# FAVOR attention stage: the projection's high/low split moved from GpSimd to ScalarE and VectorE, and the prologue of the first two batches reordered on GpSimd and ScalarE

A Trainium2 kernel in raw Bass, reviewed for correctness before it was run.

## The reference

~~~python
import numpy as np
import jax
import jax.numpy as jnp
def _softmax(x, axis=-1):
    return jax.nn.softmax(x, axis=axis)
def _gelu(x):
    return jax.nn.gelu(x, approximate=True)
def _silu(x):
    return jax.nn.silu(x)
def _sigmoid(x):
    return jax.nn.sigmoid(x)
def _layernorm(x, axis=-1, eps=1e-05):
    m = jnp.mean(x, axis=axis, keepdims=True)
    v = jnp.var(x, axis=axis, keepdims=True)
    return (x - m) / jnp.sqrt(v + eps)
def _scatter_add(tgt, idx, src, axis=0):
    return tgt.at[idx].add(src)
def _segment_sum(src, seg, n):
    return jax.ops.segment_sum(src, seg, n)
kernel_name = 'mk_macaron_d2_jaxref_r8_d034b1'
def setup_inputs(seed: int=0):
    np.random.seed(seed)
    _w = jnp.asarray
    def _L0_attn_setup():
        import jax, jax.numpy as jnp
        import numpy as np
        B, N, C = (4, 512, 128)
        H = 16
        D = C // H
        EPS = 1e-06
        def _feature_map(x):
            return jax.nn.elu(x) + 1.0
        key = jax.random.key(seed)
        k1, k2, k3, k4 = jax.random.split(key, 4)
        x = jax.random.normal(k1, (B, N, C), dtype=jnp.float32)
        Wqkv = jax.random.normal(k2, (3 * C, C), dtype=jnp.float32) * 0.02
        Wproj = jax.random.normal(k3, (C, C), dtype=jnp.float32) * 0.02
        bproj = jax.random.normal(k4, (C,), dtype=jnp.float32) * 0.02
        return {'x': x, 'Wqkv': Wqkv, 'Wproj': Wproj, 'bproj': bproj}
    _L0_attn_in = _L0_attn_setup()
    def _L0_ffn_setup():
        import jax, jax.numpy as jnp
        import numpy as np
        B, N, D = (4, 512, 128)
        E, S, F = (16, 64, 256)
        DO = 128
        EPS = 1e-05
        def _layernorm(x, g, b):
            mu = jnp.mean(x, axis=-1, keepdims=True)
            var = jnp.mean(jnp.square(x - mu), axis=-1, keepdims=True)
            return (x - mu) * jax.lax.rsqrt(var + EPS) * g + b
        key = jax.random.key(seed)
        ks = jax.random.split(key, 8)
        d = {'x': jax.random.normal(ks[0], (B, N, D), dtype=jnp.float32), 'norm_g': jnp.ones((D,), jnp.float32), 'norm_b': jnp.zeros((D,), jnp.float32), 'slot_g': jnp.ones((D,), jnp.float32), 'slot_b': jnp.zeros((D,), jnp.float32), 'scale': jnp.ones((1,), jnp.float32), 'slot_embeds': jax.random.normal(ks[1], (E, S, D), jnp.float32) / np.sqrt(D), 'Wg': jax.random.normal(ks[2], (E, D, F), jnp.float32) * np.sqrt(2.0 / (D + F)), 'bg': jnp.zeros((E, F), jnp.float32), 'Wu': jax.random.normal(ks[3], (E, D, F), jnp.float32) * np.sqrt(2.0 / (D + F)), 'bu': jnp.zeros((E, F), jnp.float32), 'Wd': jax.random.normal(ks[4], (E, F, DO), jnp.float32) * np.sqrt(2.0 / (F + DO)), 'bd': jnp.zeros((E, DO), jnp.float32)}
        return d
    _L0_ffn_in = _L0_ffn_setup()
    def _L1_attn_setup():
        import jax, jax.numpy as jnp
        import numpy as np
        import math
        EPS = 1e-06
        def favorplus_features(x, proj):
            xw = jnp.einsum('bhtd,hmd->bhtm', x, proj)
            xw = xw - jnp.max(xw, axis=-1, keepdims=True)
            x_norm_sq = jnp.sum(x * x, axis=-1, keepdims=True)
            return jnp.exp(xw) * jnp.exp(-0.5 * x_norm_sq) + EPS
        key = jax.random.key(seed)
        ks = jax.random.split(key, 6)
        B, T, d = (2, 512, 128)
        h, m = (16, 32)
        dk = d // h
        s = 1.0 / math.sqrt(d)
        return {'x': jax.random.normal(ks[0], (B, T, d), dtype=jnp.float32), 'Wq': jax.random.normal(ks[1], (d, d), dtype=jnp.float32) * s, 'Wk': jax.random.normal(ks[2], (d, d), dtype=jnp.float32) * s, 'Wv': jax.random.normal(ks[3], (d, d), dtype=jnp.float32) * s, 'Wo': jax.random.normal(ks[4], (d, d), dtype=jnp.float32) * s, 'bo': jnp.zeros((d,), dtype=jnp.float32), 'proj': jax.random.normal(ks[5], (h, m, dk), dtype=jnp.float32)}
    _L1_attn_in = _L1_attn_setup()
    def _L1_ffn_setup():
        import jax, jax.numpy as jnp
        import numpy as np
        D_IN, D_HID = (128, 512)
        def _ternary(key, shape):
            return jax.random.randint(key, shape, -1, 2).astype(jnp.float32)
        def _tlin(x, w, s):
            return jnp.einsum('bsi,oi->bso', x, w) * s
        key = jax.random.key(seed)
        ks = jax.random.split(key, 12)
        inv = lambda fan: 1.0 / np.sqrt(fan).astype(np.float32)
        return {'x': jax.random.normal(ks[0], (4, 256, D_IN), dtype=jnp.float32), 'w1_w': _ternary(ks[1], (D_HID, D_IN)), 'w1_s': jax.random.uniform(ks[2], (D_HID,), dtype=jnp.float32) * inv(D_IN), 'w2_w': _ternary(ks[3], (D_HID, D_IN)), 'w2_s': jax.random.uniform(ks[4], (D_HID,), dtype=jnp.float32) * inv(D_IN), 'h1_w': _ternary(ks[5], (D_HID, D_HID)), 'h1_s': jax.random.uniform(ks[6], (D_HID,), dtype=jnp.float32) * inv(D_HID), 'h2_w': _ternary(ks[7], (D_HID, D_HID)), 'h2_s': jax.random.uniform(ks[8], (D_HID,), dtype=jnp.float32) * inv(D_HID), 'w3_w': _ternary(ks[9], (D_IN, D_HID)), 'w3_s': jax.random.uniform(ks[10], (D_IN,), dtype=jnp.float32) * inv(D_HID)}
    _L1_ffn_in = _L1_ffn_setup()
    _d = {'L0_attn_x': _L0_attn_in['x'], 'L0_attn_Wqkv': _L0_attn_in['Wqkv'], 'L0_attn_Wproj': _L0_attn_in['Wproj'], 'L0_attn_bproj': _L0_attn_in['bproj'], 'L0_ffn_norm_g': _L0_ffn_in['norm_g'], 'L0_ffn_norm_b': _L0_ffn_in['norm_b'], 'L0_ffn_slot_g': _L0_ffn_in['slot_g'], 'L0_ffn_slot_b': _L0_ffn_in['slot_b'], 'L0_ffn_scale': _L0_ffn_in['scale'], 'L0_ffn_slot_embeds': _L0_ffn_in['slot_embeds'], 'L0_ffn_Wg': _L0_ffn_in['Wg'], 'L0_ffn_bg': _L0_ffn_in['bg'], 'L0_ffn_Wu': _L0_ffn_in['Wu'], 'L0_ffn_bu': _L0_ffn_in['bu'], 'L0_ffn_Wd': _L0_ffn_in['Wd'], 'L0_ffn_bd': _L0_ffn_in['bd'], 'L1_attn_Wq': _L1_attn_in['Wq'], 'L1_attn_Wk': _L1_attn_in['Wk'], 'L1_attn_Wv': _L1_attn_in['Wv'], 'L1_attn_Wo': _L1_attn_in['Wo'], 'L1_attn_bo': _L1_attn_in['bo'], 'L1_attn_proj': _L1_attn_in['proj'], 'L1_ffn_w1_w': _L1_ffn_in['w1_w'], 'L1_ffn_w1_s': _L1_ffn_in['w1_s'], 'L1_ffn_w2_w': _L1_ffn_in['w2_w'], 'L1_ffn_w2_s': _L1_ffn_in['w2_s'], 'L1_ffn_h1_w': _L1_ffn_in['h1_w'], 'L1_ffn_h1_s': _L1_ffn_in['h1_s'], 'L1_ffn_h2_w': _L1_ffn_in['h2_w'], 'L1_ffn_h2_s': _L1_ffn_in['h2_s'], 'L1_ffn_w3_w': _L1_ffn_in['w3_w'], 'L1_ffn_w3_s': _L1_ffn_in['w3_s']}
    _x0 = _d['L0_attn_x']
    _d['L0_attn_x'] = jax.random.normal(jax.random.fold_in(jax.random.key(seed), 1), (8, 256, 128), dtype=_x0.dtype)
    del _x0
    return _d
def reference(L0_attn_x, L0_attn_Wqkv, L0_attn_Wproj, L0_attn_bproj, L0_ffn_norm_g, L0_ffn_norm_b, L0_ffn_slot_g, L0_ffn_slot_b, L0_ffn_scale, L0_ffn_slot_embeds, L0_ffn_Wg, L0_ffn_bg, L0_ffn_Wu, L0_ffn_bu, L0_ffn_Wd, L0_ffn_bd, L1_attn_Wq, L1_attn_Wk, L1_attn_Wv, L1_attn_Wo, L1_attn_bo, L1_attn_proj, L1_ffn_w1_w, L1_ffn_w1_s, L1_ffn_w2_w, L1_ffn_w2_s, L1_ffn_h1_w, L1_ffn_h1_s, L1_ffn_h2_w, L1_ffn_h2_s, L1_ffn_w3_w, L1_ffn_w3_s):
    def _L0_attn_ref(x, Wqkv, Wproj, bproj):
        import jax, jax.numpy as jnp
        import numpy as np
        B, N, C = (4, 512, 128)
        H = 16
        D = C // H
        EPS = 1e-06
        def _feature_map(x):
            return jax.nn.elu(x) + 1.0
        b, n, c = x.shape
        qkv = jnp.einsum('bnc,fc->bnf', x, Wqkv).reshape(b, n, 3, H, D)
        qkv = jnp.transpose(qkv, (2, 0, 3, 1, 4))
        q, k, v = (qkv[0], qkv[1], qkv[2])
        q = _feature_map(q)
        k = _feature_map(k)
        kv = jnp.einsum('bhnd,bhne->bhde', k, v)
        k_sum = k.sum(axis=2)
        z = 1.0 / (jnp.einsum('bhnd,bhd->bhn', q, k_sum)[..., None] + EPS)
        out = jnp.einsum('bhnd,bhde->bhne', q, kv) * z
        out = jnp.transpose(out, (0, 2, 1, 3)).reshape(b, n, c)
        out = jnp.einsum('bnc,oc->bno', out, Wproj) + bproj
        return out
    def _L0_ffn_ref(x, norm_g, norm_b, slot_g, slot_b, scale, slot_embeds, Wg, bg, Wu, bu, Wd, bd):
        import jax, jax.numpy as jnp
        import numpy as np
        B, N, D = (4, 512, 128)
        E, S, F = (16, 64, 256)
        DO = 128
        EPS = 1e-05
        def _layernorm(x, g, b):
            mu = jnp.mean(x, axis=-1, keepdims=True)
            var = jnp.mean(jnp.square(x - mu), axis=-1, keepdims=True)
            return (x - mu) * jax.lax.rsqrt(var + EPS) * g + b
        x = _layernorm(x, norm_g, norm_b)
        se = _layernorm(slot_embeds, slot_g, slot_b) * scale
        logits = jnp.einsum('bnd,esd->bnes', x, se)
        dispatch = jax.nn.softmax(logits, axis=1)
        combine = jax.nn.softmax(logits.reshape(x.shape[0], x.shape[1], -1), axis=-1)
        slots = jnp.einsum('bnd,bnes->besd', x, dispatch)
        gate = jax.nn.gelu(jnp.einsum('besd,edf->besf', slots, Wg) + bg[None, :, None, :], approximate=False)
        up = jnp.einsum('besd,edf->besf', slots, Wu) + bu[None, :, None, :]
        eout = jnp.einsum('besf,efo->beso', gate * up, Wd) + bd[None, :, None, :]
        eout = eout.reshape(eout.shape[0], -1, eout.shape[-1])
        return jnp.einsum('bns,bso->bno', combine, eout)
    def _L1_attn_ref(x, Wq, Wk, Wv, Wo, bo, proj):
        import jax, jax.numpy as jnp
        import numpy as np
        import math
        EPS = 1e-06
        def favorplus_features(x, proj):
            xw = jnp.einsum('bhtd,hmd->bhtm', x, proj)
            xw = xw - jnp.max(xw, axis=-1, keepdims=True)
            x_norm_sq = jnp.sum(x * x, axis=-1, keepdims=True)
            return jnp.exp(xw) * jnp.exp(-0.5 * x_norm_sq) + EPS
        B, T, d = x.shape
        h, m, dk = proj.shape
        def heads(W):
            y = jnp.einsum('btd,ed->bte', x, W)
            return y.reshape(B, T, h, dk).transpose(0, 2, 1, 3)
        Q = heads(Wq) / math.sqrt(dk)
        K = heads(Wk) / math.sqrt(dk)
        V = heads(Wv)
        inv_sqrt_m = 1.0 / math.sqrt(m)
        phiQ = favorplus_features(Q, proj) * inv_sqrt_m
        phiK = favorplus_features(K, proj) * inv_sqrt_m
        KV = jnp.einsum('bhtm,bhtd->bhmd', phiK, V)
        Ksum = jnp.sum(phiK, axis=2)
        num = jnp.einsum('bhtm,bhmd->bhtd', phiQ, KV)
        den = jnp.einsum('bhtm,bhm->bht', phiQ, Ksum)[..., None] + EPS
        out_heads = num / den
        merged = out_heads.transpose(0, 2, 1, 3).reshape(B, T, d)
        return jnp.einsum('btd,ed->bte', merged, Wo) + bo
    def _L1_ffn_ref(x, w1_w, w1_s, w2_w, w2_s, h1_w, h1_s, h2_w, h2_s, w3_w, w3_s):
        import jax, jax.numpy as jnp
        import numpy as np
        D_IN, D_HID = (128, 512)
        def _ternary(key, shape):
            return jax.random.randint(key, shape, -1, 2).astype(jnp.float32)
        def _tlin(x, w, s):
            return jnp.einsum('bsi,oi->bso', x, w) * s
        h = jax.nn.silu(_tlin(x, w1_w, w1_s)) * _tlin(x, w2_w, w2_s)
        h = jax.nn.gelu(_tlin(h, h1_w, h1_s), approximate=False)
        h = jax.nn.gelu(_tlin(h, h2_w, h2_s), approximate=False)
        return _tlin(h, w3_w, w3_s)
    x = L0_attn_x
    x = x + 0.5 * _L0_ffn_ref(_layernorm(x, axis=-1), L0_ffn_norm_g, L0_ffn_norm_b, L0_ffn_slot_g, L0_ffn_slot_b, L0_ffn_scale, L0_ffn_slot_embeds, L0_ffn_Wg, L0_ffn_bg, L0_ffn_Wu, L0_ffn_bu, L0_ffn_Wd, L0_ffn_bd)
    x = x + _L0_attn_ref(_layernorm(x, axis=-1), L0_attn_Wqkv, L0_attn_Wproj, L0_attn_bproj)
    x = x + 0.5 * _L0_ffn_ref(_layernorm(x, axis=-1), L0_ffn_norm_g, L0_ffn_norm_b, L0_ffn_slot_g, L0_ffn_slot_b, L0_ffn_scale, L0_ffn_slot_embeds, L0_ffn_Wg, L0_ffn_bg, L0_ffn_Wu, L0_ffn_bu, L0_ffn_Wd, L0_ffn_bd)
    x = x + 0.5 * _L1_ffn_ref(_layernorm(x, axis=-1), L1_ffn_w1_w, L1_ffn_w1_s, L1_ffn_w2_w, L1_ffn_w2_s, L1_ffn_h1_w, L1_ffn_h1_s, L1_ffn_h2_w, L1_ffn_h2_s, L1_ffn_w3_w, L1_ffn_w3_s)
    x = x + _L1_attn_ref(_layernorm(x, axis=-1), L1_attn_Wq, L1_attn_Wk, L1_attn_Wv, L1_attn_Wo, L1_attn_bo, L1_attn_proj)
    x = x + 0.5 * _L1_ffn_ref(_layernorm(x, axis=-1), L1_ffn_w1_w, L1_ffn_w1_s, L1_ffn_w2_w, L1_ffn_w2_s, L1_ffn_h1_w, L1_ffn_h1_s, L1_ffn_h2_w, L1_ffn_h2_s, L1_ffn_w3_w, L1_ffn_w3_s)
    return x
_drawn_inputs = setup_inputs
def setup_inputs(seed=0):
    import zlib
    import numpy as np
    out = dict(_drawn_inputs(seed))
    spreads = {'L0_ffn_norm_g': (1.0, 0.2),
     'L0_ffn_norm_b': (0.0, 0.1),
     'L0_ffn_slot_g': (1.0, 0.2),
     'L0_ffn_slot_b': (0.0, 0.1),
     'L0_ffn_bg': (0.0, 0.1),
     'L0_ffn_bu': (0.0, 0.1),
     'L0_ffn_bd': (0.0, 0.1),
     'L1_attn_bo': (0.0, 0.1)}
    factors = {}
    for name, (base, spread) in spreads.items():
        noise = np.random.default_rng([zlib.crc32(name.encode()), seed]).standard_normal(out[name].shape)
        drawn = base * np.exp(spread * noise) if base else spread * noise
        out[name] = jnp.asarray(drawn.astype(out[name].dtype))
    for name, factor in factors.items():
        out[name] = (out[name] * factor).astype(out[name].dtype)
    return out
~~~

## The kernel before

This version passed the check below.

Parts that the change does not touch are left out, as marked.

~~~python
from contextlib import ExitStack
import concourse.bass as bass
import concourse.mybir as mybir
import numpy as np
ALU = mybir.AluOpType
ACT = mybir.ActivationFunctionType
F32 = mybir.dt.float32
F32R = mybir.dt.float32r
AX_X = mybir.AxisListType.X
P = 128
BATCHES, SEQ, D = 8, 256, 128
TILES = BATCHES * SEQ // P
PER = SEQ // P
EXPERTS, SLOTS, FE = 16, 64, 256
NSLOT = EXPERTS * SLOTS
ST = NSLOT // P
OW = D + 2
HEADS, HD = 16, 8
FEAT = 32
HF = HEADS * FEAT
FG = HF // P
VA = P // FEAT * HD + P // FEAT
NORMS = SEQ + FG * VA
HID = 512
HK = HID // P
CHUNK = 512
CHUNKS = BATCHES * SEQ // CHUNK
LN_EPS = 1e-5
ATT_EPS = 1e-6
QK_SCALE = HD ** -0.5
LN_STEPS = {"m": 11, "a": 4}
MOE_TOTALS = dict(
# ... lines 33 to 40 left out
FFN_TOTALS = dict(
# ... lines 42 to 44 left out
TOTALS = {"m0": MOE_TOTALS, "m1": MOE_TOTALS, "f0": FFN_TOTALS, "f1": FFN_TOTALS}
def as32(ap):
    return ap.bitcast(F32)
def build(nc, ins, out, stages=("m0", "la", "m1", "f0", "fa", "f1")):
    ffns = [st for st in stages if st in ("f0", "f1")]
    before = dict(zip(stages, ("init",) + tuple(stages[:-1])))
    with ExitStack() as ctx:
        def sb(name, shape, dtype=F32, scope=ctx):
            return scope.enter_context(nc.sbuf_tensor(name, shape, dtype))
        sems = {}
        def sem(name):
# ... lines 56 to 58 left out
            if name not in sems:
                sems[name] = ctx.enter_context(nc.semaphore(name))
# ... lines 61 to 191 left out
        ps = ctx.enter_context(nc.psum_tensor("ps", [P, 8, 512], F32))
# ... lines 193 to 212 left out
        def _(sp):
# ... lines 214 to 256 left out
            for c in range(CHUNKS):
                sp.wait_ge(sem(f"{last}_x"), 2 * c + 2)
                sp.dma_start(view[:, 4 * c:4 * c + 4, :], x[:, 4 * c:4 * c + 4, :]).then_inc(sem("stored"), 16)
            sp.wait_ge(sem("stored"), 16 * CHUNKS)
        @block.gpsimd
        def _(pool):
# ... lines 263 to 265 left out
            def slot_scale():
                pool.wait_ge(sem("se_moments"), ST)
                go = Steps("se_scale")
                pool.tensor_scalar(se_r[:, 0, :], se_stat[:, :, 7], LN_EPS, None, ALU.add).then_inc(go.sem, go.step())
                pool.wait_ge(go.sem, go.n)
                pool.tensor_tensor(se_r[:, 1, :], se_r[:, 0, :], half_power[:, 0:ST], ALU.pow).then_inc(go.sem, go.step())
            def norm(st, b, p):
                moe_ln = st[0] == "m"
                key = "m" if moe_ln else "a"
                pool.wait_ge(*reached(f"{before[st]}_x", b + 1, pool))
                go = Steps(f"{st}_pool", b * LN_STEPS[key])
                var = moments[:, batch(b), 1]
# ... lines 278 to 283 left out
                if moe_ln:
                    pool.tensor_tensor(r[:, 4:6], scale, scale, ALU.mult).then_inc(go.sem, go.step())
                    pool.wait_ge(go.sem, plain(pool, go.n))
                    pool.tensor_tensor(r[:, 0:2], r[:, 4:6], var, ALU.mult).then_inc(go.sem, go.step())
                    pool.wait_ge(go.sem, plain(pool, go.n))
                    pool.tensor_scalar(r[:, 4:6], r[:, 0:2], LN_EPS, None, ALU.add).then_inc(go.sem, go.step())
                    pool.wait_ge(go.sem, plain(pool, go.n))
                    pool.tensor_tensor(r[:, 0:2], r[:, 4:6], half_power[:, 0:2], ALU.pow).then_inc(go.sem, go.step())
                    pool.wait_ge(go.sem, plain(pool, go.n))
                    pool.tensor_tensor(r[:, 6:8], r[:, 0:2], scale, ALU.mult).then_inc(go.sem, go.step())
                    pool.wait_ge(go.sem, plain(pool, go.n))
                    scale = r[:, 6:8]
                if due(b - 1):
                    pool.wait_ge(*reached(f"{st}_turned", b - 1, pool))
                if isinstance(b, int) and b == 0 and before[st] != "init":
                    pool.wait_ge(*reached(f"{before[st]}_turned", BATCHES, pool))
                pool.tensor_tensor(z_in[:, p], x[:, batch(b), :],
                                          moments[:, batch(b), 0:1].broadcast_to([P, PER, D]), ALU.subtract).then_inc(go.sem, go.step())
                pool.wait_ge(go.sem, plain(pool, go.n))
                pool.tensor_tensor(z_in[:, p], z_in[:, p], scale.unsqueeze(2).broadcast_to([P, PER, D]), ALU.mult).then_inc(go.sem, go.step())
                if moe_ln:
                    pool.wait_ge(go.sem, plain(pool, go.n))
                    pool.tensor_tensor(z_in[:, p], z_in[:, p],
                                              affine[:, 0:1, :].broadcast_to([P, PER, D]), ALU.mult).then_inc(go.sem, go.step())
                    pool.wait_ge(go.sem, plain(pool, go.n))
                    pool.tensor_tensor(z_in[:, p], z_in[:, p],
                                              affine[:, 1:2, :].broadcast_to([P, PER, D]), ALU.add).then_inc(go.sem, go.step())
            def moe_pool(st):
# ... lines 312 to 316 left out
                def slot_shifts(b, p):
# ... lines 318 to 320 left out
                    go = Steps(f"{st}_shift", b * 3)
                    pool.tensor_tensor(shift_s[:, p], negmax_s[:, p, :], lnz_s[:, p, :], ALU.subtract).then_inc(go.sem, go.step())
                    pool.wait_ge(go.sem, plain(pool, go.n))
                    pool.tensor_copy(shift_hi[:, p], shift_s[:, p]).then_inc(go.sem, go.step())
                    pool.wait_ge(go.sem, plain(pool, go.n))
                    pool.tensor_tensor(shift_lo[:, p], shift_s[:, p], as32(shift_hi[:, p]), ALU.subtract).then_inc(go.sem, go.step())
                norm(st, 0, 0)
                if st == "m0":
# ... lines 329 to 340 left out
                step(0, 0, 0)
                looped(pool, step, 1, BATCHES - 3)
                step(BATCHES - 3, 2, 1)
                step(BATCHES - 2, 3, 0, False)
                def low_weights(e, p):
                    pool.wait_ge(*reached(f"{st}_whi", e + 1, pool))
                    pool.tensor_tensor(wx_lo[:, p, :], wx[:, p, 0:2 * FE], as32(wx_hi[:, p, :]), ALU.subtract).then_inc(sem(f"{st}_wlo"), 1)
                def low_slots(e, t, p):
                    src = expert_io[:, t + 1, p * CHUNK:p * CHUNK + CHUNK] if isinstance(t, int) else \
                        expert_io[:, bass.ds(t + 1, 1), p * CHUNK:p * CHUNK + CHUNK].rearrange("p a n -> p (a n)")
                    pool.wait_ge(*reached(f"{st}_eshi", e + 1, pool))
                    pool.tensor_tensor(es_lo[:, p, :], src, as32(es_hi[:, p, :]), ALU.subtract).then_inc(sem(f"{st}_eslo"), 1)
                low_weights(0, 0)
                low_weights(1, 1)
                low_slots(0, 0, 0)
                low_slots(1, 0, 1)
                with pool.Fori(1, ST) as t:
                    for p in range(2):
                        low_weights(t * 2 + p, p)
                        low_slots(t * 2 + p, t, p)
            def favor_pool(st):
                def low(b, p):
                    pool.wait_ge(*reached(f"{st}_qkthi", b + 1, pool))
                    pool.wait_ge(*reached(f"{st}_qkt", b + 1, pool))
                    pool.tensor_tensor(fa_qkt_lo[:, p], fa_qkt[:, p], as32(fa_qkt_hi[:, p]), ALU.subtract).then_inc(sem(f"{st}_qktlo"), 1)
                def step(b, j, p, ahead=True):
                    if ahead:
                        norm(st, b + 2, p)
                    low(b + 1, 1 - p)
                norm(st, 0, 0)
                if before[st] != "init":
                    pool.wait_ge(sem(f"{before[st]}_x"), BATCHES)
                pool.wait_ge(sem("ld_w"), 16 * 12)
                pool.tensor_scalar(proj_hi[:], proj_bd[:], 1.0, None, ALU.mult).then_inc(sem("proj_split"), 1)
                pool.wait_ge(sem("proj_split"), 1)
                pool.tensor_tensor(proj_lo[:], proj_bd[:], as32(proj_hi[:]), ALU.subtract).then_inc(sem("proj_split"), 1)
                low(0, 0)
                norm(st, 1, 1)
                step(0, 0, 0)
                looped(pool, step, 1, BATCHES - 3)
                step(BATCHES - 3, 2, 1)
                step(BATCHES - 2, 3, 0, False)
            for st in stages:
                if st[0] == "m":
                    pool.wait_ge(sem("ld_affine"), 16)
                    moe_pool(st)
                elif st in ("f0", "f1"):
                    for b in range(BATCHES):
                        if b == 4 and st == ffns[0]:
                            if before[st] != "init":
                                pool.wait_ge(sem(f"{before[st]}_x"), BATCHES)
                            pool.wait_ge(sem("ld_ffw"), 16)
                            for n, part in enumerate((slice(H1, H2), slice(H2, ffw.shape[1]))):
                                pool.tensor_scalar(ffw_hi[:, part], ffw[:, part], 1.0, None, ALU.mult).then_inc(sem("deep_w"), 1)
                                pool.wait_ge(sem("deep_w"), 2 * n + 1)
                                pool.tensor_tensor(ffw_lo[:, part], ffw[:, part], as32(ffw_hi[:, part]), ALU.subtract).then_inc(sem("deep_w"), 1)
                        norm(st, b, b % 2)
                elif st == "fa":
                    favor_pool(st)
                else:
                    all_batches(pool, lambda b, j, p: norm(st, b, p))
        @block.tensor
        def _(pe):
            def turn(dst, src):
                return pe.transpose(dst, src, ident[:])
            def three(dst, a_hi, a_lo, b_hi, b_lo, start, stop):
                pe.matmul(dst, a_hi, b_lo, start=start, stop=False, skip_group_check=True)
                pe.matmul(dst, a_lo, b_hi, start=False, stop=False, skip_group_check=True)
# ... lines 409 to 554 left out
            def linear_attention_tensor(st):
                def tokens(b, p):
                    turn_batch(st, b, p, 4 * p + 2)
                def first(b, p):
                    B = 4 * p
# ... lines 560 to 573 left out
                def sums(b, p):
                    B = 4 * p
# ... lines 576 to 706 left out
            def favor_tensor(st):
                def tokens(b, p):
                    turn_batch(st, b, p, 1)
                def queries(b, p):
# ... lines 711 to 713 left out
                    mm.then_inc(sem(f"{st}_qktp"), 1)
                def values(b, p):
                    for i in range(PER):
                        mm = pe.matmul(ps[:, 3, i * P:i * P + P], fa_zt[:, p, i * P:i * P + P], fw[:, 2, :], start=True, stop=True)
# ... lines 718 to 746 left out
                            mm = turn(ps[:, i, g * P:g * P + P], fa_phi[:, p, i, g * P:g * P + P])
                        mm.then_inc(sem(f"{st}_phitp"), 1)
                    pe.wait_ge(*reached(f"{st}_kv", b + 1))
                    for i in range(PER):
                        pe.wait_ge(*reached(f"{st}_phit", b * 2 + (i + 1)))
                        for g in range(FG):
                            mm = pe.matmul(ps[:, 2, i * SEQ + g * VA:i * SEQ + g * VA + VA], fa_phit[:, p, i, g, :], fa_kv[:, p, g, :],
                                           start=True, stop=True)
                    mm.then_inc(sem(f"{st}_np"), 1)
                def outputs(b, p):
                    pe.wait_ge(*reached(f"{st}_o", b + 1))
                    for i in range(PER):
                        mm = turn(ps[:, 0, i * P:i * P + P], fa_o[:, p, i, :])
                    mm.then_inc(sem(f"{st}_otp"), 1)
                def project(b, p):
                    pe.wait_ge(*reached(f"{st}_ot", b + 1))
                    for i in range(PER):
                        mm = pe.matmul(ps[:, 0, SEQ + i * P:SEQ + i * P + P], fa_ot[:, p, i * P:i * P + P], fw[:, 3, :], start=True, stop=True)
                    mm.then_inc(sem(f"{st}_yp"), 1)
                def step(b, j, p, ahead=True, last=False):
                    if not last:
                        products(b + 1, 1 - p)
                    sums(b, p)
                    if ahead:
                        tokens(b + 2, p)
                        queries(b + 2, p)
                    outputs(b, p)
                    if ahead:
                        values(b + 2, p)
                    project(b, p)
                pe.wait_ge(sem("proj_split"), 2)
                tokens(0, 0)
                queries(0, 0)
                values(0, 0)
                products(0, 0)
                tokens(1, 1)
                queries(1, 1)
                values(1, 1)
                step(0, 0, 0)
                looped(pe, step, 1, BATCHES - 3)
                step(BATCHES - 3, 2, 1)
                step(BATCHES - 2, 3, 0, False)
                step(BATCHES - 1, 3, 1, False, True)
            pe.wait_ge(sem("ld_const"), 16)
            for st in stages:
                if before[st] != "init":
                    pe.wait_ge(sem(f"{before[st]}_x"), BATCHES)
                if st == "la" or before[st] == "init" and st != "m0":
                    pe.wait_ge(sem("ld_w"), 16 * 12)
                {"m": moe_tensor, "l": linear_attention_tensor, "f": ffn_tensor}[st[0]](st) if st != "fa" else favor_tensor(st)
        @block.scalar
        def _(act):
            def moe_scalar(st):
                def tokens(b, p):
                    act.wait_ge(*reached(f"{st}_turned", b + 1))
                    act.copy(zt_hi[:, p, :], ps[:, 4, 0:SEQ]).then_inc(sem(f"{st}_zthi"), 1)
                def copies(b, p, i):
                    if i == 0 and due(b - 1):
                        act.wait_ge(*reached(f"{st}_slots", b - 1))
                    act.wait_ge(*reached(f"{st}_rows", b * 2 + (i + 1)))
                    act.copy(logits[:, p, i, :], ps[:, 6 - 2 * i:8 - 2 * i, :].rearrange("p h n -> p (h n)"))\
                        .then_inc(sem(f"{st}_copied"), 1)
                def sums(b, p, ks):
                    for k in ks:
                        act.wait_ge(*reached(f"{st}_maxs", b * 4 + (k + 1)))
# ... lines 812 to 830 left out
                def slots_out(b, j, p):
                    act.wait_ge(*reached(f"{st}_slots", b + 1))
                    store_slots(act.copy, j, p, 0).then_inc(sem(f"{st}_slots_a"), 1)
                def weights_of(e, t, p):
                    act.wait_ge(*reached(f"{st}_wgu{p}", (t + 1) * 16))
                    if due(e * 2 - 2):
                        act.wait_ge(*reached(f"{st}_up", e * 2 - 2))
                    act.copy(wx_hi[:, p, :], wx[:, p, 0:2 * FE]).then_inc(sem(f"{st}_whi"), 1)
                def slots_of(e, t, p):
                    src = expert_io[:, t + 1, p * CHUNK:p * CHUNK + CHUNK] if isinstance(t, int) else \
                        expert_io[:, bass.ds(t + 1, 1), p * CHUNK:p * CHUNK + CHUNK].rearrange("p a n -> p (a n)")
                    act.copy(es_hi[:, p, :], src).then_inc(sem(f"{st}_eshi"), 1)
                act.preload_act_table_set("natural_log_exp_and_others")
                tokens(0, 0)
# ... lines 845 to 883 left out
                def expert(e, t, p, ahead=True):
                    gelus(e, p)
                    if ahead:
                        weights_of(e + 2, t + 1, p)
                        slots_of(e + 2, t + 1, p)
                act.wait_ge(sem("ld_w"), 16 * 12)
                act.wait_ge(*reached(f"{st}_slots_b", BATCHES))
                act.wait_ge(*reached(f"{st}_slots_a", BATCHES))
# ... lines 892 to 900 left out
                def stage(b, j, p):
                    if due((b - 1) * 2):
                        act.wait_ge(*reached(f"{st}_combined", (b - 1) * 2))
                    src = comb[:, b, 0:ST // 2, :] if isinstance(b, int) else comb[:, bass.ds(b, 1), 0:ST // 2, :].rearrange("p a t n -> p (a t) n")
                    act.copy(logits[:, p, 0, :].rearrange("p (t n) -> p t n", t=ST // 2), src).then_inc(sem(f"{st}_staged_a"), 1)
                all_batches(act, stage)
            def linear_attention_scalar(st):
                def first(b, p):
                    B = 4 * p
                    act.wait_ge(*reached(f"{st}_turned", b + 1))
                    act.copy(la_zt[:, p, :], ps[:, B + 2, 0:SEQ]).then_inc(sem(f"{st}_zt"), 1)
                    act.wait_ge(*reached(f"{st}_qkp", b + 1))
                    act.activation(la_exp[:, p, :], ps[:, B, :], ACT.Exp).then_inc(sem(f"{st}_exp"), 1)
                    act.activation(la_relu[:, p, :], ps[:, B, :], ACT.Relu).then_inc(sem(f"{st}_relu"), 1)
                    act.wait_ge(*reached(f"{st}_vp", b + 1))
                    act.copy(la_v[:, p, :, 0:D], ps[:, B + 1, 0:SEQ].rearrange("p (i d) -> p i d", i=PER)).then_inc(sem(f"{st}_v"), 1)
                def denominators(b, p):
                    act.wait_ge(*reached(f"{st}_op", b + 1))
# ... lines 919 to 926 left out
            def ffn_scalar(st):
                def tokens(c, q):
                    act.wait_ge(*reached(f"{st}_turned", 2 * c + 2))
                    act.copy(fz_hi[:, q, :], ps[:, 6 + q, :]).then_inc(sem(f"{st}_zthi"), 1)
                def silus(c, q, os):
                    for o in os:
# ... lines 933 to 940 left out
                def high(n):
                    c, o = n // HK, n % HK
                    act.wait_ge(*reached(f"{st}_mixed", n + 1))
                    act.copy(even_hi[:, c % 2, o, :], whole[:, o, :]).then_inc(sem(f"{st}_mixhi"), 1)
                def gelus(j, layer, q):
                    for o in range(HK):
# ... lines 947 to 956 left out
                if st == ffns[0]:
                    act.wait_ge(sem("ld_ffw"), 16)
                    for part in (slice(0, W12), slice(W12, H1)):
                        act.copy(ffw_hi[:, part], ffw[:, part]).then_inc(sem("first_w_hi"), 1)
                for j in range(CHUNKS // 2 + 1):
                    c = 2 * j
# ... lines 963 to 967 left out
                    if c < CHUNKS:
# ... lines 969 to 974 left out
                        if j == 0 and st == ffns[0]:
                            act.wait_ge(sem("deep_w"), 4)
                            act.wait_ge(sem("first_w_lo"), 2)
                            act.activation(ffw[:, W12:], as32(ffw_lo[:, W12:]), ACT.Abs, accum_out=low_sum[:, 0:1]).then_inc(sem("low_sum"), 1)
                        gelus(j, 1, 1)
                        gelus(j, 2, 0)
                        gelus(j, 2, 1)
            def favor_scalar(st):
                def tokens(b, p):
                    act.wait_ge(*reached(f"{st}_turned", b + 1))
                    act.copy(fa_zt[:, p, :], ps[:, 1, 0:SEQ]).then_inc(sem(f"{st}_zt"), 1)
                    act.wait_ge(*reached(f"{st}_qktp", b + 1))
                    act.mul(fa_qkt_hi[:, p], ps[:, 1, :], QK_SCALE).then_inc(sem(f"{st}_qkthi"), 1)
                    act.mul(fa_qkt[:, p], ps[:, 1, :], QK_SCALE).then_inc(sem(f"{st}_qkt"), 1)
                def values(b, p):
                    act.activation(fa_sq[:, p, :], ps[:, 1, :], ACT.Square, scale=QK_SCALE * 0.5 ** 0.5).then_inc(sem(f"{st}_sq"), 1)
                    act.wait_ge(*reached(f"{st}_vp", b + 1))
                    act.copy(fa_vaug[:, p, :, :, 0:VA - 4], ps[:, 3, 0:SEQ].rearrange("p (i g d) -> p i g d", i=PER, g=FG))\
                        .then_inc(sem(f"{st}_v"), 1)
                def exponentials(b, p, n):
                    act.wait_ge(*reached(f"{st}_sub", b * 4 + (2 * n + 2)))
                    phi = fa_phi[:, p, 2 - 2 * n:4 - 2 * n].rearrange("p a f -> p (a f)")
                    act.activation(phi, phi, ACT.Exp).then_inc(sem(f"{st}_exp"), 1)
                def turned(b, p):
                    for i in range(PER):
                        act.wait_ge(*reached(f"{st}_phitp", b * 2 + (i + 1)))
                        act.copy(fa_phit[:, p, i].rearrange("p g n -> p (g n)"), ps[:, i, :]).then_inc(sem(f"{st}_phit"), 1)
                def outputs(b, p):
                    act.wait_ge(*reached(f"{st}_otp", b + 1))
                    act.copy(fa_ot[:, p, :], ps[:, 0, 0:SEQ]).then_inc(sem(f"{st}_ot"), 1)
                def step(b, j, p, ahead=True, last=False):
                    turned(b, p)
                    if not last:
                        exponentials(b + 1, 1 - p, 0)
                    if ahead:
                        tokens(b + 2, p)
                    outputs(b, p)
                    if ahead:
                        values(b + 2, p)
                    if not last:
                        exponentials(b + 1, 1 - p, 1)
                act.wait_ge(*reached(f"{st}_vones", 1))
                tokens(0, 0)
                values(0, 0)
                exponentials(0, 0, 0)
                exponentials(0, 0, 1)
                tokens(1, 1)
                values(1, 1)
                step(0, 0, 0)
                looped(act, step, 1, BATCHES - 3)
                step(BATCHES - 3, 2, 1)
                step(BATCHES - 2, 3, 0, False)
                step(BATCHES - 1, 3, 1, False, True)
            for st in stages:
                if before[st] != "init":
                    act.wait_ge(sem(f"{before[st]}_x"), BATCHES)
                if before[st] == "init" and st != "m0":
                    act.wait_ge(sem("ld_w"), 16 * 12)
                {"m": moe_scalar, "l": linear_attention_scalar, "f": ffn_scalar}[st[0]](st) if st != "fa" else favor_scalar(st)
        @block.vector
        def _(dve):
            def after(st, b):
                go = Steps(f"{st}_mom", b * 4)
                if due(b):
                    dve.wait_ge(*reached(f"{st}_x", b, dve))
                for i in range(PER):
                    src = x[:, b * PER + i, :] if isinstance(b, int) else x[:, bass.ds(b * PER + i, 1), :].rearrange("p a d -> p (a d)")
                    dve.bn_stats(bn6[:, i, :], src).then_inc(go.sem, go.step())
                dve.wait_ge(go.sem, plain(dve, go.n))
                for i in range(PER):
                    dve.bn_aggr(fresh[:, i, :], bn6[:, i, :]).then_inc(go.sem, go.step())
                dve.wait_ge(go.sem, plain(dve, go.n))
                dve.tensor_copy(moments[:, batch(b), :], fresh[:]).then_inc(sem(f"{st}_x"), 1)
            def moments_of(bs):
                for b in bs:
                    if b % 4 == 0:
                        dve.wait_ge(sem(f"ld_x{b // 4}"), 16)
                    after("init", b)
            def moe_vector(st):
# ... lines 1054 to 1063 left out
                def max_s(b, p, ks):
                    for k in ks:
                        dve.wait_ge(*reached(f"{st}_columns", b * 4 + (k + 1)))
                        dve.tensor_reduce(negmax_s[:, p, 2 * k:2 * k + 2], ps[:, k, :].rearrange("p (t n) -> p t n", t=2),
                                          AX_X, ALU.max, negate=True).then_inc(sem(f"{st}_maxs"), 1)
                def subtract(b, p):
                    dve.wait_ge(*reached(f"{st}_spread", b + 1))
                    for i in range(PER):
# ... lines 1072 to 1076 left out
                def swapped_slots():
# ... lines 1078 to 1082 left out
                    for h in range(2):
                        dve.tensor_tensor(swapped[1][:, :, 1 - h, :], pairs[:, :, h, :],
                                          as32(swapped[0][:, :, 1 - h, :]), ALU.subtract).then_inc(sem("se_ready"), 1)
                    dve.wait_ge(sem("se_ready"), 6)
                tokens(0, 0)
# ... lines 1088 to 1128 left out
                def sum_columns(t):
                    block_t = expert_io[:, t, :] if isinstance(t, int) else expert_io[:, bass.ds(t, 1), :].rearrange("p a n -> p (a n)")
                    dve.tensor_copy(block_t.rearrange("p (b o) -> p b o", o=OW)[:, :, D:OW], two[:].rearrange("p (b o) -> p b o", o=2)).then_inc(sem(f"{st}_sums"), 1)
                dve.wait_ge(sem("ld_w"), 16 * 12)
                mix(0, 0)
                with dve.Fori(0, ST - 1) as t:
# ... lines 1135 to 1166 left out
            def linear_attention_vector(st):
# ... lines 1168 to 1172 left out
                def sums(b, p):
                    B = 4 * p
# ... lines 1175 to 1208 left out
            def ffn_vector(st):
                def tokens(c, q):
                    dve.wait_ge(*reached(f"{st}_zthi", c + 1))
                    dve.tensor_tensor(fz_lo[:, q, :], ps[:, 6 + q, :], as32(fz_hi[:, q, :]), ALU.subtract).then_inc(sem(f"{st}_ztlo"), 1)
                def low(hi, lo, o):
                    dve.tensor_tensor(lo[:, o, :], whole[:, o, :], as32(hi[:, o, :]), ALU.subtract).then_inc(sem(f"{st}_lo"), 1)
                def mixes(c, q, os):
                    for o in os:
# ... lines 1217 to 1222 left out
                        dve.scalar_tensor_tensor(whole[:, o, :], ps[:, 2 * (o % 2) + 1, :], ffn_s[:, 1, o:o + 1], silu_out[:, o % 2, :],
                                                 ALU.mult, ALU.mult).then_inc(sem(f"{st}_mixed"), 1)
                        if n % (2 * HK) >= 1:
                            low_mixed(n - 1)
# ... lines 1227 to 1246 left out
                if st == ffns[0]:
                    for n, part in enumerate((slice(0, W12), slice(W12, H1))):
                        dve.wait_ge(sem("first_w_hi"), n + 1)
                        dve.tensor_tensor(ffw_lo[:, part], ffw[:, part], as32(ffw_hi[:, part]), ALU.subtract).then_inc(sem("first_w_lo"), 1)
                for j in range(CHUNKS // 2 + 1):
                    c = 2 * j
# ... lines 1253 to 1267 left out
                    if c < CHUNKS:
                        splits(j, 1, 1)
                        if j == 0 and st == ffns[0]:
                            dve.wait_ge(sem("low_turned"), 1)
                            dve.tensor_reduce(low_sum[0:1, 1:2], ps[0:1, 0, 0:P], AX_X, ALU.max).then_inc(sem("low_sum"), 1)
                            dve.wait_ge(sem("low_sum"), 2)
                            dve.tensor_scalar(split_w[:], low_sum[0:1, 1:2], 0.0, None, ALU.not_equal).then_inc(sem("low_known"), 1)
                        splits(j, 2, 0)
                        splits(j, 2, 1)
            def favor_vector(st):
# ... lines 1278 to 1284 left out
                def shifts(b, p):
# ... lines 1286 to 1289 left out
                    dve.tensor_tensor(cc[:, 1, :], ps[:, 3, NORMS:NORMS + 4 * HEADS], cc[:, 0, :], ALU.add).then_inc(go.sem, go.step())
                def subtract(b, p, n):
                    dve.wait_ge(*reached(f"{st}_maxs", b * 5 + 5))
                    for a in (2 - 2 * n, 3 - 2 * n):
                        dve.tensor_tensor(fa_phi[:, p, a, :].rearrange("p (h m) -> p h m", m=FEAT),
                                          ps[:, 4 + a, :].rearrange("p (h m) -> p h m", m=FEAT),
                                          fa_c[:, p, 1, a * HEADS:a * HEADS + HEADS].unsqueeze(2).broadcast_to([P, HEADS, FEAT]),
                                          ALU.subtract).then_inc(sem(f"{st}_sub"), 1)
                def guards(b, p):
                    for n in range(2):
                        dve.wait_ge(*reached(f"{st}_exp", b * 2 + (n + 1)))
                        phi = fa_phi[:, p, 2 - 2 * n:4 - 2 * n].rearrange("p a f -> p (a f)")
                        dve.tensor_scalar(phi, phi, ATT_EPS, None, ALU.add).then_inc(sem(f"{st}_phi"), 1)
                def sums(b, p):
                    dve.wait_ge(*reached(f"{st}_kvp", b + 1))
                    dve.tensor_tensor(fa_kv[:, p], ps[:, 3, SEQ:SEQ + FG * VA].rearrange("p (g v) -> p g v", g=FG),
                                      featmask[:].unsqueeze(1).broadcast_to([P, FG, VA]), ALU.mult).then_inc(sem(f"{st}_kv"), 1)
                def divide(b, p):
                    go = Steps(f"{st}_steps", b * 3)
                    dve.wait_ge(*reached(f"{st}_np", b + 1))
                    num = ps[:, 2, :].rearrange("p (i r) -> p i r", i=PER)[:, :, 0:FG * VA].rearrange("p i (g v) -> p i g v", g=FG)
                    den = fa_den[:, p, :].rearrange("p (i g h) -> p i g h", i=PER, g=FG)
                    dve.tensor_scalar(den, num[:, :, :, VA - 4:VA], ATT_EPS * FEAT, None, ALU.add).then_inc(go.sem, go.step())
                    dve.wait_ge(go.sem, go.n)
                    dve.reciprocal(fa_den[:, p, :], fa_den[:, p, :]).then_inc(go.sem, go.step())
                    dve.wait_ge(go.sem, go.n)
                    for i in range(PER):
                        last = dve.tensor_tensor(fa_o[:, p, i, :].rearrange("p (g h d) -> p g h d", g=FG, h=4),
                                                 num[:, i, :, 0:VA - 4].rearrange("p g (h d) -> p g h d", h=4),
                                                 den[:, i].unsqueeze(3).broadcast_to([P, FG, 4, HD]), ALU.mult)
                    last.then_inc(sem(f"{st}_o"), 1)
                def residual(b, p):
                    dve.wait_ge(*reached(f"{st}_yp", b + 1))
                    dve.tensor_tensor(fa_y[:, p], ps[:, 0, SEQ:2 * SEQ].rearrange("p (i d) -> p i d", i=PER),
                                      bo_bc[:].unsqueeze(1).broadcast_to([P, PER, D]), ALU.add).then_inc(sem(f"{st}_yout"), 1)
                    dve.wait_ge(*reached(f"{st}_yout", b + 1))
                    xb = x[:, batch(b), :]
                    go = Steps(f"{st}_steps", b * 3 + 2)
                    dve.tensor_tensor(xb, xb, fa_y[:, p], ALU.add).then_inc(go.sem, go.step())
                    dve.wait_ge(go.sem, plain(dve, go.n))
                    after(st, b)
                def step(b, j, p):
                    more = not (isinstance(b, int) and b == BATCHES - 1)
                    guards(b, p)
                    if more:
                        maxima(b + 1, 1 - p)
                    sums(b, p)
                    if more:
                        shifts(b + 1, 1 - p)
                        subtract(b + 1, 1 - p, 0)
                    divide(b, p)
                    if more:
                        subtract(b + 1, 1 - p, 1)
                    residual(b, p)
                dve.memset(fa_vaug[:, :, :, :, VA - 4:VA], 1.0).then_inc(sem(f"{st}_vones"), 1)
                maxima(0, 0)
                shifts(0, 0)
                subtract(0, 0, 0)
                subtract(0, 0, 1)
                all_batches(dve, step)
            dve.memset(two[:], 2.0).then_inc(sem("dve_two"), 1)
            dve.memset(guard[:], ATT_EPS).then_inc(sem("dve_two"), 1)
            dve.wait_ge(sem("ld_const"), 16)
            dve.tensor_copy(ident_r[:], ident[:]).then_inc(sem("dve_const"), 1)
            dve.wait_ge(sem("dve_const"), 1)
            moments_of((0, 1))
            if "m0" in stages:
                dve.wait_ge(sem("ld_se"), 32)
                go = Steps("se_steps")
                for k in range(2):
                    dve.tensor_tensor(cols[:, 3 + k:4 + k], cols[:, k:k + 1], cols[:, 2:3], ALU.mult).then_inc(go.sem, go.step())
                for t in range(ST):
                    dve.bn_stats(se_stat[:, t, 0:6], logits[:, 1, 0, t * D:t * D + D]).then_inc(go.sem, go.step())
                dve.wait_ge(go.sem, go.n)
                for t in range(ST):
                    dve.bn_aggr(se_stat[:, t, 6:8], se_stat[:, t, 0:6]).then_inc(sem("se_moments"), 1)
            moments_of((2, 3))
            if "m0" in stages:
                dve.wait_ge(sem("se_scale"), 2)
                dve.wait_ge(sem("se_moments"), ST)
                for t in range(ST):
                    row = logits[:, 1, 0, t * D:t * D + D]
                    dve.tensor_scalar(row, row, se_stat[:, t, 6:7], se_r[:, 1, t:t + 1], ALU.subtract, ALU.mult).then_inc(sem("se_norm"), 1)
                flat = logits[:, 0, 0, :]
                for k in range(2):
                    dve.wait_ge(sem("se_turned"), 4 * k + 4)
                    dve.tensor_scalar(flat[:, k * 512:k * 512 + 512], ps[:, k, :], cols[:, 3:4], cols[:, 4:5], ALU.mult, ALU.add).then_inc(go.sem, go.step())
                dve.wait_ge(go.sem, go.n)
                dve.tensor_copy(se_hi[:, 0, :], flat).then_inc(sem("se_ready"), 1)
                dve.wait_ge(sem("se_ready"), 1)
                dve.tensor_tensor(se_lo[:, 0, :], flat, as32(se_hi[:, 0, :]), ALU.subtract).then_inc(sem("se_ready"), 1)
            if stages[0] != "m0":
                moments_of((4, 5, 6, 7))
            for st in stages:
                if before[st] != "init":
                    dve.wait_ge(sem(f"{before[st]}_x"), BATCHES)
                if before[st] == "init" and st != "m0":
                    dve.wait_ge(sem("ld_w"), 16 * 12)
                if st == "f0":
                    dve.tensor_scalar(w3_s[:, 1:2], w3_s[:, 0:1], 0.5, None, ALU.mult).then_inc(sem("w3_half"), 1)
                {"m": moe_vector, "l": linear_attention_vector, "f": ffn_vector}[st[0]](st) if st != "fa" else favor_vector(st)
def arrange(a):
# ... lines 1392 to 1425 left out
def kernel(**inputs):
# ... lines 1427 to 1430 left out
    ins = {k[3:]: nc.dram_tensor(k, v.shape, F32, kind="ExternalInput").ap() for k, v in arrays.items()}
    out = nc.dram_tensor("out_0", (BATCHES * SEQ, D), F32, kind="ExternalOutput").ap()
# ... lines 1433 to 1436 left out
~~~

## The change

The change shortens the start-up of the `fa` stage. The split of `proj_bd` into `proj_hi` and `proj_lo` leaves GpSimd, so GpSimd can normalise batches 0 and 1 back to back. ScalarE now makes the high part and VectorE the low part, and TensorE waits for them only just before the first `products`. ScalarE also takes the tokens and values of batch 1 before the exponentials of batch 0, so the second batch's front end overlaps the first batch's softmax work.

~~~diff
--- before.py
+++ after.py
@@ -367,16 +367,10 @@
                     if ahead:
                         norm(st, b + 2, p)
                     low(b + 1, 1 - p)
                 norm(st, 0, 0)
-                if before[st] != "init":
-                    pool.wait_ge(sem(f"{before[st]}_x"), BATCHES)
-                pool.wait_ge(sem("ld_w"), 16 * 12)
-                pool.tensor_scalar(proj_hi[:], proj_bd[:], 1.0, None, ALU.mult).then_inc(sem("proj_split"), 1)
-                pool.wait_ge(sem("proj_split"), 1)
-                pool.tensor_tensor(proj_lo[:], proj_bd[:], as32(proj_hi[:]), ALU.subtract).then_inc(sem("proj_split"), 1)
+                norm(st, 1, 1)
                 low(0, 0)
-                norm(st, 1, 1)
                 step(0, 0, 0)
                 looped(pool, step, 1, BATCHES - 3)
                 step(BATCHES - 3, 2, 1)
                 step(BATCHES - 2, 3, 0, False)
@@ -773,12 +767,12 @@
                     outputs(b, p)
                     if ahead:
                         values(b + 2, p)
                     project(b, p)
-                pe.wait_ge(sem("proj_split"), 2)
                 tokens(0, 0)
                 queries(0, 0)
                 values(0, 0)
+                pe.wait_ge(sem("proj_lo"), 1)
                 products(0, 0)
                 tokens(1, 1)
                 queries(1, 1)
                 values(1, 1)
@@ -1013,14 +1007,15 @@
                         values(b + 2, p)
                     if not last:
                         exponentials(b + 1, 1 - p, 1)
                 act.wait_ge(*reached(f"{st}_vones", 1))
+                act.copy(proj_hi[:], proj_bd[:]).then_inc(sem("proj_hi"), 1)
                 tokens(0, 0)
                 values(0, 0)
+                tokens(1, 1)
+                values(1, 1)
                 exponentials(0, 0, 0)
                 exponentials(0, 0, 1)
-                tokens(1, 1)
-                values(1, 1)
                 step(0, 0, 0)
                 looped(act, step, 1, BATCHES - 3)
                 step(BATCHES - 3, 2, 1)
                 step(BATCHES - 2, 3, 0, False)
@@ -1341,8 +1336,10 @@
                     if more:
                         subtract(b + 1, 1 - p, 1)
                     residual(b, p)
                 dve.memset(fa_vaug[:, :, :, :, VA - 4:VA], 1.0).then_inc(sem(f"{st}_vones"), 1)
+                dve.wait_ge(sem("proj_hi"), 1)
+                dve.tensor_tensor(proj_lo[:], proj_bd[:], as32(proj_hi[:]), ALU.subtract).then_inc(sem("proj_lo"), 1)
                 maxima(0, 0)
                 shifts(0, 0)
                 subtract(0, 0, 0)
                 subtract(0, 0, 1)
~~~

## The check

The check is the build for the chip, then a run in the instruction-level simulator with its race detector on. The run must end, and the outputs must be finite and agree with the reference within bounds. The ways it can end:

A. it passes
B. a data race: two accesses to the same memory (SBUF, PSUM or DRAM) that nothing orders, a PSUM bank conflict among them
C. a semaphore race: a wait that different increments can meet, or an increment or clear that is not ordered with a wait and can change what the wait sees
D. deadlock or hang: instructions wait on each other for ever, whether the build finds the cycle, the simulator stops, or the run times out
E. NaN or inf turns up in an output or on the way
F. wrong values: finite, but they differ from the reference by more than the check allows
G. a read of memory that was never written or still holds another tile's data, or an access out of bounds
H. the build refuses the kernel: no space, an operand or instruction that the hardware rules do not allow, or a check of the builder such as low-precision accumulation
I. the chip stops the program with an error

## The review, before the run

**Projection split.** ScalarE writes `proj_hi` and increments `proj_hi` once. VectorE waits for 1, writes `proj_lo` and increments `proj_lo` once. TensorE has `pe.wait_ge(sem("proj_lo"), 1)` before `products(0, 0)`, which orders both writes for TensorE. In the default stage order, ScalarE and VectorE wait for `f0_x` at 8 before the stage, and both passed `ld_w` in the m stages. An ACT copy into a rounded high part and a DVE subtract into a low part already exist (`fz_hi`, `fz_lo`). Safe.

**GpSimd's dropped wait on `f0_x` at 8.** `norm(st, 1, 1)` waits for `f0_x` at 2. `norm(st, 0, 0)` already waited for every `f0_turned`, so `z_in` is free. `low(0, 0)` waits for `fa_qkthi` and `fa_qkt`, which ScalarE raises only after its own wait for 8. Safe.

**Deadlock.** ScalarE `tokens(1, 1)` needs TensorE `tokens(1, 1)`, which follows `products(0, 0)`. That needs GpSimd `low(0, 0)`, ScalarE's batch 0 products and `proj_lo`. None of these needs ScalarE's exponentials. `norm(1, 1)` does not need `low(0, 0)`. No cycle.

**Bank 1.** TensorE's batch 1 transposes follow `products(0, 0)`, whose norm matmuls consume `fa_sq`. ScalarE's reads of bank 1 for batch 0 should therefore be complete. The relevant waits are in omitted lines and unchanged.

**Bank 3: least trusted.** Three kinds of data share it. Values occupy columns 0:256 and the KV sums 256:400. The norms start at `NORMS` = 256 + 4·36 = 400 and run to 464.

- VectorE `shifts(0, 0)` reads `ps[:, 3, NORMS:NORMS + 4 * HEADS]`.
- TensorE `values(1, 1)` writes `ps[:, 3, i * P:i * P + P]`. The visible body of `values` has no wait before the matmul.
- ScalarE `values(1, 1)` then reads `ps[:, 3, 0:SEQ]`.

Before the change, an indirect chain ordered these. TensorE `queries(1, 1)` must wait for ScalarE's batch 1 `fa_zt`. ScalarE issued that copy after `exponentials(0, 0, 1)`, which waits for `fa_sub` at 4. VectorE raises `fa_sub` only after `shifts(0, 0)`. So `values(1, 1)` came after the norm read.

After the change, ScalarE runs `tokens(1, 1)` and `values(1, 1)` before either exponential. `fa_zt` for batch 1 now depends only on TensorE's transpose and ScalarE's own earlier work. TensorE goes from `products(0, 0)` through `tokens(1, 1)` and `queries(1, 1)` into `values(1, 1)` without hearing from VectorE about batch 0's maxima, shift or subtract. VectorE meanwhile has four 512-column maxima before the shift. Nothing visible orders the bank 3 write against the bank 3 read. ScalarE's copy of batch 1 values is equally unordered with that read.

The columns are disjoint, so the norms are not overwritten, and the matmul's start flag clears bits rather than data. The conflict is over the bank: the Trainium skill's PSUM page says two engines must not touch one bank and quadrant at once, even at different columns, and even when both read.

In the steady state the order holds. TensorE runs `outputs(b, p)` before `values(b + 2, p)`. That waits for `fa_o`, which VectorE raises after `shifts(b + 1, 1 - p)`. Only the prologue loses its guard. A hidden wait in `turn_batch` could save it, but that helper is shared between stages. The three omitted lines of `queries` have room for little beyond the `zt` wait and its loop.

**Semaphore count and numerics.** One net semaphore is added, and each new wait has one increment. The same high/low decomposition is computed, and the bound should not notice the engine change.

Chances: A 0.19, B 0.72, C 0.02, D 0.03, E 0.01, F 0.01, G 0.01, H 0.01, I 0.00.
Forecast: B.

## The result

The version failed with a data race.

~~~text
PsumBankConflict: PSUM bank conflict (core 0): PE WRITE(ps) and the earlier DVE READ(ps) both use PSUM bank 3, partitions 0-31, and nothing orders them: the earlier instruction is DVE instruction #810 and engine PE is only synchronized with DVE instructions through #805. Two engines may not access one 2048-byte PSUM bank within the same 32-partition quadrant at the same time, reads included and whether or not their bytes overlap (here partitions 0-127 on DVE and 0-127 on PE): the bank is one single-ported RAM per partition and the hardware does not arbitrate. On trn2 the NEFF runs to completion and NRT reports TRAINIUM_NC_ERROR_TYPE_PSUM_COLLISION (NRT_EXEC_COMPLETED_WITH_ERR, code 1004), a colliding read can return corrupted data and a colliding Activation or DVE write is mostly dropped; measured for every pairing of a PE write, an Activation read or write and a DVE read or write in one block, clean across quadrants and across banks. Order the two with a semaphore wait, or put them on different banks. (neuron-cc's scheduler fences such pairs, in a pass concourse does not run; Tile serializes the accesses to each PSUM bank.)
Prior Instruction I-9474 : DVE TensorTensor wait:S[fa_norms]>=1 out=[dt.float32@fa_c_set+64:[[256, 128], [1, 64]]] in=[dt.float32@ps_set+1936:[[4096, 128], [1, 64]], dt.float32@fa_c_set:[[256, 128], [1, 64]]] op=AluOpType.add  update:S[fa_maxs]++1
Current Instruction I-4581 :  PE Matmult out=[dt.float32@ps_set+1536:[[4096, 128], [1, 128]]] in=[dt.float32@fw_set+256:[[512, 128], [1, 128]], dt.float32@fa_zt_set+256:[[512, 128], [1, 128]]] start_tensor_calc=True stop_tensor_calc=True tile_size=(128, 128) tile_position=(0, 0) 
~~~

## The repair

A later version passed the same check. Against the failing version:

~~~diff
--- before.py
+++ after.py
@@ -769,18 +769,19 @@
                         values(b + 2, p)
                     project(b, p)
                 tokens(0, 0)
                 queries(0, 0)
                 values(0, 0)
                 pe.wait_ge(sem("proj_lo"), 1)
                 products(0, 0)
                 tokens(1, 1)
                 queries(1, 1)
+                pe.wait_ge(*reached(f"{st}_maxs", 5))
                 values(1, 1)
                 step(0, 0, 0)
                 looped(pe, step, 1, BATCHES - 3)
                 step(BATCHES - 3, 2, 1)
                 step(BATCHES - 2, 3, 0, False)
                 step(BATCHES - 1, 3, 1, False, True)
             pe.wait_ge(sem("ld_const"), 16)
             for st in stages:
                 if before[st] != "init":
~~~

## Why

**The fault.** The ScalarE prologue of `favor_scalar` now runs `tokens(1, 1)` and `values(1, 1)` before `exponentials(0, 0, 0)` and `exponentials(0, 0, 1)`. The old order carried an ordering between two other engines that no line states directly.

The old chain ran as follows.

- VectorE ran `maxima(0, 0)`, `shifts(0, 0)`, then the two `subtract` calls. `subtract` waits for `fa_maxs` at `b * 5 + 5`, which is 5 for batch 0, and raises `fa_sub`.
- ScalarE's `exponentials(0, 0, 1)` waited for `fa_sub` at 4. Only then did ScalarE copy batch 1's `fa_zt`.
- TensorE's `values(1, 1)` reads `fa_zt[:, p, ...]` with `p` = 1. It therefore could not write bank 3 until VectorE had finished reading the norms there.

After the change, batch 1's `fa_zt` needs nothing that follows `shifts(0, 0)`. TensorE passes `products(0, 0)`, `tokens(1, 1)` and `queries(1, 1)` and writes bank 3 while VectorE may still be at its maxima or the shift.

**Matching the message.** Bank 3 starts at element 3 · 512 = 1536 of `ps`.

- The VectorE read is at `ps_set+1936`, which is 1536 + 400. `NORMS` is 256 + 4 · 36 = 400, so this is the read of `ps[:, 3, NORMS:NORMS + 4 * HEADS]`. The wait `S[fa_norms]>=1` and the output `fa_c_set+64` fit batch 0 with `p` = 0.
- The TensorE write is at `ps_set+1536`, with `fw_set+256` (`fw[:, 2, :]`) and `fa_zt_set+256`. That fits the first matmul (`i` = 0) of `values` with `p` = 1; next to batch 0's shift, that is `values(1, 1)`.

The columns are disjoint, 0:128 against 400:464, so the conflict is over the bank. The tool says TensorE is synchronised with VectorE only through #805, and the read is #810. Five increments of `fa_maxs` per batch fit that gap if the read is the last of the five. #805 would then be the `proj_lo` subtract that TensorE waits for. This count is an inference.

**The repair.** The one added line, `pe.wait_ge(*reached(f"{st}_maxs", 5))`, stands before `values(1, 1)` on TensorE. The message shows that the conflicting read itself carries `update:S[fa_maxs]++1`. The maxima come before it in VectorE's program order, so it supplies the fifth increment. The wait makes the write follow the read, which is a cure and not a silencing.

It also orders ScalarE's bank 3 copy of batch 1's values, because that copy waits for `fa_vp`. It adds no cycle: the maxima and the shift need `products(0, 0)`, which TensorE has already issued. ScalarE's new order is kept, and the later version passed.

**Not involved.** The repair leaves the GpSimd reordering, the dropped waits there and the move of the projection split as they were, and it passed.

**Not settled.** The message names one conflict, so whether the tool would also have named ScalarE's copy against the same read is not shown. The bodies of `queries`, `products`, `maxima` and `turn_batch` are partly or wholly omitted. Undoing only the ScalarE reordering should also restore the old chain; this is not run.

## On a chip

Yes, if the two accesses overlap in time: the PSUM page of the Trainium skill says the hardware does not arbitrate two engines on one bank and quadrant. The run then ends with status 1004, and the colliding read can return wrong data, here the norms that feed batch 0's shift. That rests on the skill page and the tool message; how often the two would overlap in this kernel was not measured.

## The review in hindsight

The forecast was right in letter and place. The deciding step was to ask what the old ScalarE order had guaranteed for the other engines: "Before the change, an indirect chain ordered these." From there the review traced `fa_zt` back to `fa_sub` and `shifts(0, 0)`, and named the same read and write that the tool reported.

It also placed the conflict at the bank, having worked out that columns 0:256 and 400:464 do not meet. A check of overlapping columns alone would have called this safe.

It left 0.19 for a pass because a wait might sit in omitted lines. The tool settled that: TensorE was synchronised only through #805. The claim "Only the prologue loses its guard" also held up, since one wait in the prologue was enough for the later version to pass.

## What to carry to other kernels

When work on one engine is moved earlier, list which waits it used to stand behind, and check whether two other engines relied on that chain. Compare PSUM accesses of two different engines by bank and quadrant rather than by column, with reads against reads included. Check a pipeline's prologue separately from its steady state, since here the steady state kept its ordering through `fa_o` while the prologue lost its own. The remedy here was a wait on the semaphore that the earlier reader itself increments, for a count that cannot be reached before that read is done, placed before the write to the shared bank.
